# Prologue: zeroing of the node accumulator split over DMA, GpSimd and ScalarE, with the early loads moved between queues

A Trainium2 kernel in raw Bass, reviewed for correctness before it was run.

## The reference

~~~python
import numpy as np
import jax
import jax.numpy as jnp
def _softmax(x, axis=-1):
    return jax.nn.softmax(x, axis=axis)
def _gelu(x):
    return jax.nn.gelu(x, approximate=True)
def _silu(x):
    return jax.nn.silu(x)
def _sigmoid(x):
    return jax.nn.sigmoid(x)
def _layernorm(x, axis=-1, eps=1e-05):
    m = jnp.mean(x, axis=axis, keepdims=True)
    v = jnp.var(x, axis=axis, keepdims=True)
    return (x - m) / jnp.sqrt(v + eps)
def _scatter_add(tgt, idx, src, axis=0):
    return tgt.at[idx].add(src)
def _segment_sum(src, seg, n):
    return jax.ops.segment_sum(src, seg, n)
kernel_name = 'mk_gnn_preln_d1_gnn_r32_4bff94'
def setup_inputs(seed: int=0):
    np.random.seed(seed)
    _w = jnp.asarray
    def _rec_inputs():
        import jax
        import jax.numpy as jnp
        _gk = jax.random.key(seed)
        x = -1.686e-05 + 1 * jax.random.normal(jax.random.fold_in(_gk, 1), (3125, 160), jnp.float32)
        _s = jax.random.randint(jax.random.fold_in(_gk, 2), (25000,), 0, 3125, jnp.int32)
        _d = jax.random.randint(jax.random.fold_in(_gk, 3), (25000,), 0, 3125, jnp.int32)
        _loop = jnp.arange(3125, dtype=jnp.int32)
        src = jnp.concatenate([_s, _d, _loop])
        dst = jnp.concatenate([_d, _s, _loop])
        _o = jnp.argsort(dst, stable=True)
        src = src[_o]
        dst = dst[_o]
        edge_attr_4 = -0.000107899 + 1.00008 * jax.random.normal(jax.random.fold_in(_gk, 11), (53125, 4), jnp.float32)
        edge_attr_8 = jax.random.uniform(jax.random.fold_in(_gk, 12), (53125, 8), jnp.float32, 0.0, 1)
        return (x, src, dst, edge_attr_4, edge_attr_8)
    x, src, dst, edge_attr_4, edge_attr_8 = _rec_inputs()
    def _L0_gnn_setup():
        import jax, jax.numpy as jnp
        import numpy as np
        N = 50000
        E = 25000
        MUL0 = 64
        MUL1 = 32
        NB = 8
        HID = 64
        WNUM = MUL0 + MUL0 + MUL1 + MUL1
        D_IN = MUL0 + 3 * MUL1
        AVG_DEG = E / N
        key = jax.random.key(seed)
        ks = jax.random.split(key, 16)
        p = lambda i, s: jax.random.normal(ks[i], s, jnp.float32)
        return {'node_features': p(0, (N, D_IN)), 'edge_sh': p(1, (E, 4)), 'edge_embed': jax.random.uniform(ks[2], (E, NB), jnp.float32), 'W1_s': p(3, (MUL0, MUL0)), 'W1_v': p(4, (MUL1, MUL1)), 'fc_w1': p(5, (NB, HID)), 'fc_b1': jnp.zeros((HID,), jnp.float32), 'fc_w2': p(6, (HID, WNUM)) * 0.1, 'fc_b2': jnp.zeros((WNUM,), jnp.float32), 'W2_s': p(7, (96, 96)), 'W2_v': p(8, (96, MUL1)), 'Wsc_s': p(9, (MUL0, 96)), 'Wsc_v': p(10, (MUL1, MUL1)), 'edge_index': jax.random.randint(ks[11], (2, E), 0, N)}
    _L0_gnn_all = _L0_gnn_setup()
    _L0_gnn_in = {k: v for k, v in _L0_gnn_all.items() if k in ('W1_s', 'W1_v', 'fc_w1', 'fc_b1', 'fc_w2', 'fc_b2', 'W2_s', 'W2_v', 'Wsc_s', 'Wsc_v')}
    del _L0_gnn_all
    return {'x': x, 'src': src, 'dst': dst, 'edge_attr_4': edge_attr_4, 'edge_attr_8': edge_attr_8, 'L0_gnn_W1_s': _L0_gnn_in['W1_s'], 'L0_gnn_W1_v': _L0_gnn_in['W1_v'], 'L0_gnn_fc_w1': _L0_gnn_in['fc_w1'], 'L0_gnn_fc_b1': _L0_gnn_in['fc_b1'], 'L0_gnn_fc_w2': _L0_gnn_in['fc_w2'], 'L0_gnn_fc_b2': _L0_gnn_in['fc_b2'], 'L0_gnn_W2_s': _L0_gnn_in['W2_s'], 'L0_gnn_W2_v': _L0_gnn_in['W2_v'], 'L0_gnn_Wsc_s': _L0_gnn_in['Wsc_s'], 'L0_gnn_Wsc_v': _L0_gnn_in['Wsc_v']}
def reference(x, src, dst, edge_attr_4, edge_attr_8, L0_gnn_W1_s, L0_gnn_W1_v, L0_gnn_fc_w1, L0_gnn_fc_b1, L0_gnn_fc_w2, L0_gnn_fc_b2, L0_gnn_W2_s, L0_gnn_W2_v, L0_gnn_Wsc_s, L0_gnn_Wsc_v):
    import jax
    import jax.numpy as jnp
    def _L0_gnn_ref(node_features, edge_sh, edge_embed, W1_s, W1_v, fc_w1, fc_b1, fc_w2, fc_b2, W2_s, W2_v, Wsc_s, Wsc_v, edge_index):
        import jax, jax.numpy as jnp
        import numpy as np
        N = 50000
        E = 25000
        MUL0 = 64
        MUL1 = 32
        NB = 8
        HID = 64
        WNUM = MUL0 + MUL0 + MUL1 + MUL1
        D_IN = MUL0 + 3 * MUL1
        AVG_DEG = E / N
        n = node_features.shape[0]
        s = node_features[:, :MUL0]
        v = node_features[:, MUL0:].reshape(n, MUL1, 3)
        xs = s @ W1_s / np.sqrt(MUL0)
        xv = jnp.einsum('nmc,mk->nkc', v, W1_v) / np.sqrt(MUL1)
        src, dst = (edge_index[0], edge_index[1])
        sh0 = edge_sh[:, 0]
        sh1 = edge_sh[:, 1:4]
        w = jax.nn.silu(edge_embed @ fc_w1 + fc_b1) @ fc_w2 + fc_b2
        w_ss = w[:, :MUL0]
        w_sv = w[:, MUL0:2 * MUL0]
        w_vs = w[:, 2 * MUL0:2 * MUL0 + MUL1]
        w_vv = w[:, 2 * MUL0 + MUL1:]
        xs_e = xs[src]
        xv_e = xv[src]
        m0_a = w_ss * xs_e * sh0[:, None]
        m1_a = (w_sv * xs_e)[:, :, None] * sh1[:, None, :]
        m1_b = w_vs[:, :, None] * xv_e * sh0[:, None, None]
        m0_b = w_vv * jnp.einsum('emc,ec->em', xv_e, sh1) / np.sqrt(3.0)
        msg = jnp.concatenate([m0_a, m0_b, m1_a.reshape(-1, MUL0 * 3), m1_b.reshape(-1, MUL1 * 3)], axis=1)
        agg = jax.ops.segment_sum(msg, dst, num_segments=n) / np.sqrt(AVG_DEG)
        agg_s = agg[:, :96]
        agg_v = agg[:, 96:].reshape(n, 96, 3)
        out_s = agg_s @ W2_s / np.sqrt(96.0)
        out_v = jnp.einsum('nmc,mk->nkc', agg_v, W2_v) / np.sqrt(96.0)
        out_s = out_s + s @ Wsc_s / np.sqrt(MUL0)
        out_v = out_v + jnp.einsum('nmc,mk->nkc', v, Wsc_v) / np.sqrt(MUL1)
        scalars = jax.nn.silu(out_s[:, :MUL0])
        gates = jax.nn.silu(out_s[:, MUL0:MUL0 + MUL1])
        gated = out_v * gates[:, :, None]
        feats = jnp.concatenate([scalars, gated.reshape(n, MUL1 * 3)], axis=1)
        return node_features + feats
    edge_index = jnp.stack([src, dst])
    h = jnp.maximum(_layernorm(x, axis=-1), 0.0)
    x = x + _L0_gnn_ref(h, edge_attr_4, edge_attr_8, L0_gnn_W1_s, L0_gnn_W1_v, L0_gnn_fc_w1, L0_gnn_fc_b1, L0_gnn_fc_w2, L0_gnn_fc_b2, L0_gnn_W2_s, L0_gnn_W2_v, L0_gnn_Wsc_s, L0_gnn_Wsc_v, edge_index)
    return x
_drawn_inputs = setup_inputs
def setup_inputs(seed=0):
    import zlib
    import numpy as np
    out = dict(_drawn_inputs(seed))
    spreads = {'L0_gnn_fc_b1': (0.0, 0.1), 'L0_gnn_fc_b2': (0.0, 0.1)}
    factors = {}
    for name, (base, spread) in spreads.items():
        noise = np.random.default_rng([zlib.crc32(name.encode()), seed]).standard_normal(out[name].shape)
        drawn = base * np.exp(spread * noise) if base else spread * noise
        out[name] = jnp.asarray(drawn.astype(out[name].dtype))
    for name, factor in factors.items():
        out[name] = (out[name] * factor).astype(out[name].dtype)
    return out
~~~

## The kernel before

This version passed the check below.

~~~python
from contextlib import ExitStack
import concourse.bass as bass
from concourse import mybir
F32 = mybir.dt.float32
I32 = mybir.dt.int32
ALU = mybir.AluOpType
ACT = mybir.ActivationFunctionType
AX = mybir.AxisListType
N = 3125
E = 53125
D = 160
S0, V0, NC = 64, 32, 3
VD = V0 * NC
NB, HID, WN = 8, 64, 192
TE = 128
QT = 4
NQ = -(-E // (TE * QT))
NT = NQ * QT
EP = NT * TE
SLOTS = 4
NI = NQ // SLOTS
WIN = 16
AC = 3
NTN = 125
NN = N // NTN
WIDE = 112
G = 5
NG = NN // G
LEAD = 3
EPS = 1e-5
ZERO_POOL = 4500
WARM_NODES = 17
WARM = 14
assert NI * SLOTS == NQ and NN * NTN == N and NG * G == NN and NI - LEAD == NN - 2
def build(nc, x, src_t, dst_t, dst_q, sh_t, emb_t, w1s, w1v, fc1, fb1, fc2, fb2, w2s, w2v, wscs, wscv, out):
    ctx = ExitStack()
    with ctx:
        def sb(name, shape, dt=F32):
            return ctx.enter_context(nc.sbuf_tensor(name, shape, dt))
        def sem(name):
            return ctx.enter_context(nc.semaphore(name))
        x_flat = sb("x_sb", [NTN, NN * D])
        z_flat = sb("z_sb", [NTN, NN * D])
        hT_flat = sb("hT", [VD, NN * 2 * NTN])
        x_sb = x_flat.rearrange("p (t d) -> p t d", d=D)
        z_sb = z_flat.rearrange("p (t d) -> p t d", d=D)
        hT = hT_flat.rearrange("p (t a n) -> p t a n", a=2, n=NTN)
        wo0 = sb("wo0", [128, 96 + V0])
        wo1 = sb("wo1", [128, 2 * V0])
        wo2 = sb("wo2", [128, 2 * V0])
        w_s = sb("w_s", [VD, 96 + S0])
        w_v = sb("w_v", [VD, 2, NC, V0])
        fc1_sb = sb("fc1_sb", [128, HID])
        emb = sb("emb", [128, SLOTS, QT * TE])
        fb1_sb = sb("fb1_sb", [HID, 1])
        fc2_sb = sb("fc2_sb", [128, WN])
        src_sb = sb("src_sb", [128, NT], I32)
        dstrel = sb("dstrel", [128, NT + QT])
        sh_sb = sb("sh_sb", [128, NT + QT, 4])
        iota = sb("iota", [128, WIN, 4])
        base = sb("base", [1, NT])
        base_i = sb("base_i", [1, NT], I32)
        widest_i = sb("widest_i", [1, 1], I32)
        agg = sb("agg", [128, (N + WIN) * AC])
        ps = ctx.enter_context(nc.psum_tensor("ps", [128, 8, 512], F32))
        table = nc.dram_tensor("table", [N, D], F32, kind="Internal").ap()
        dmin_d = nc.dram_tensor("dmin_d", [NQ, QT], F32, kind="Internal").ap()
        spread_d = nc.dram_tensor("spread_d", [NQ, QT], F32, kind="Internal").ap()
        agg_v = agg[:, 0:N * AC].rearrange("p (n c) -> p n c", c=AC)
        xv = x.rearrange("(t p) d -> p t d", p=NTN)
        tablev = table.rearrange("(t p) d -> p t d", p=NTN)
        def vec(ap):
            return ap.rearrange("p (m c) -> p c m", c=NC)
        hid = sb("hid", [128, 2, QT * TE])
        tmp = ctx.enter_context(ExitStack())
        def sbt(name, shape, dt=F32):
            return tmp.enter_context(nc.sbuf_tensor(name, shape, dt))
        ident = sbt("ident", [128, 128])
        zero = sbt("zero", [128, 1])
        eps = sbt("eps", [NTN, 1])
        root = sbt("root", [NTN, 1])
        prod = sbt("prod", [NTN, NN, D])
        stats = sbt("stats", [NTN, NN, 6])
        meanvar = sbt("meanvar", [NTN, NN, 2])
        rstd = sbt("rstd", [NTN, NN])
        nmr = sbt("nmr", [NTN, NN])
        w_v_in = sbt("w_v_in", [VD, 2, V0])
        own_c = sbt("own_c", [VD, NC])
        dst_sb = sbt("dst_sb", [128, NT], I32)
        minb = sbt("minb", [128, NT])
        dq = sbt("dq", [NQ, QT, TE], I32)
        dmin = sbt("dmin", [NQ, QT])
        dmax = sbt("dmax", [NQ, QT])
        spread = sbt("spread", [NQ, QT])
        qrow = sbt("qrow", [NQ, 1])
        early = sbt("early", [NQ, QT])
        spreadrow = sbt("spreadrow", [1, NT])
        widest = sbt("widest", [1, 1])
        s_x = [sem(f"s_x{g}") for g in range(NG)]
        s_idx, s_dq, s_wn, s_wo, s_oz = (sem("s_" + n) for n in ("idx", "dq", "wn", "wo", "oz"))
        s_pz, s_ident, s_iota, s_agg, s_zero = (sem("s_" + n) for n in ("pz", "ident", "iota", "agg", "zero"))
        s_stat, s_std, s_rstd, s_z, s_hT, s_hTsb = (sem("s_" + n) for n in ("stat", "std", "rstd", "z", "hT", "hTsb"))
        s_tstat = sem("s_tstat")
        s_prod, s_sb, s_tabw, s_scaled, s_dve = (
            sem("s_" + n) for n in ("prod", "sb", "tabw", "scaled", "dve"))
        s_mm, s_mmout, s_mmb, s_spread = (sem("s_" + n) for n in ("mm", "mmout", "mmb", "spread"))
        node_loads = [
            (w_s[0:S0, 0:96], wscs), (w_s[0:S0, 96:160], w1s),
            (w_v_in[:, 0, :], w1v.unsqueeze(1).broadcast_to([V0, NC, V0])),
            (w_v_in[:, 1, :], wscv.unsqueeze(1).broadcast_to([V0, NC, V0])),
        ]
        other_loads = [
            (fc1_sb[0:NB, :], fc1), (fb1_sb[:, :], fb1), (fc2_sb[0:HID, :], fc2), (fc2_sb[HID:HID + 1, :], fb2),
            (wo0[0:96, 0:96], w2s), (wo0[96:128, 96:128], w2v[S0:96, :]),
            (wo1[0:64, 0:V0], w2v[0:S0, :]), (wo1[64:128, V0:2 * V0], w2v[0:S0, :]),
            (wo2[0:64, V0:2 * V0], w2v[0:S0, :]), (wo2[64:96, 0:V0], w2v[S0:96, :]),
            (wo2[96:128, V0:2 * V0], w2v[S0:96, :]),
        ]
        stores = [(0, 6, 3), (6, 12, 6), (12, 18, 9), (18, 22, 11), (22, NN, 13)]
        TABLE_IN = 32 * len(stores)
        def hT_ps(t):
            return ps[0:VD, t % 4, 0:2 * NTN].rearrange("p (a n) -> p a n", a=2)
        def prod_ps(t):
            return ps[0:NTN, 4 + (t // 2) % 4, D * (t % 2):D * (t % 2) + D]
        def pair_ps(k):
            return ps[0:NTN, 4 + k % 4, 0:2 * D].rearrange("p (t d) -> p t d", d=D)
        with nc.Block() as block:
            @block.sync
            def _(sp):
                for g in range(NG):
                    for lo, hi in ((0, WIDE), (WIDE, NTN)):
                        sp.dma_start(x_sb[lo:hi, g * G:g * G + G, :], xv[lo:hi, g * G:g * G + G, :]).then_inc(s_x[g], 16)
                sp.dma_start(src_sb[:, :], src_t).then_inc(s_idx, 16)
                sp.dma_start(dst_sb[:, :], dst_t).then_inc(s_idx, 16)
                sp.dma_start(sh_sb[:, :, :], sh_t).then_inc(s_idx, 16)
                sp.wait_ge(s_oz, 1)
                for dst, w in other_loads:
                    sp.dma_start(dst, w).then_inc(s_wo, 16)
                for t0, t1, pairs in stores:
                    sp.wait_ge(s_sb, pairs)
                    for lo, hi in ((0, WIDE), (WIDE, NTN)):
                        sp.dma_start(tablev[lo:hi, t0:t1, :], prod[lo:hi, t0:t1, :]).then_inc(s_tabw, 16)
            @block.gpsimd
            def _(pool):
                nc.gpsimd.memset(ident[:, :], 0.0).then_inc(s_ident, 1)
                pool.wait_ge(s_ident, 1)
                nc.gpsimd.affine_select(out=ident[:, :], in_=ident[:, :], compare_op=ALU.not_equal, fill=1.0, base=0,
                                        pattern=[[-1, 128]], channel_multiplier=1).then_inc(s_ident, 1)
                nc.gpsimd.iota(qrow[:, :], pattern=[[0, 1]], base=0, channel_multiplier=NTN,
                               allow_small_or_imprecise_dtypes=True).then_inc(s_iota, 1)
                nc.gpsimd.memset(fc1_sb[:, :], 0.0)
                nc.gpsimd.memset(fc2_sb[:, :], 0.0)
                nc.gpsimd.memset(wo0[:, :], 0.0)
                nc.gpsimd.memset(wo1[:, :], 0.0)
                nc.gpsimd.memset(wo2[:, :], 0.0).then_inc(s_oz, 1)
                nc.gpsimd.memset(dstrel[:, NT:], 0.0)
                nc.gpsimd.iota(iota[:, :, :], pattern=[[1, WIN], [0, 4]], base=0, channel_multiplier=0,
                               allow_small_or_imprecise_dtypes=True).then_inc(s_iota, 1)
                nc.gpsimd.memset(hid[:, :, :], 1.0).then_inc(s_agg, 1)
                nc.gpsimd.memset(emb[:, :, :], 0.0).then_inc(s_agg, 1)
                pool.wait_ge(s_mm, 1)
                nc.gpsimd.dma_start(dmin_d, dmin[:, :]).then_inc(s_mmout, 16)
                nc.gpsimd.dma_start(spread_d, spread[:, :]).then_inc(s_mmout, 16)
                pool.wait_ge(s_mmout, 32)
                flat = dmin_d.rearrange("q t -> (q t)").unsqueeze(0)
                nc.gpsimd.dma_start(minb[:, :], flat.broadcast_to([128, NT])).then_inc(s_mmb, 16)
                nc.gpsimd.dma_start(base[:, :], flat).then_inc(s_mmb, 16)
                nc.gpsimd.dma_start(spreadrow[:, :], spread_d.rearrange("q t -> (q t)").unsqueeze(0)).then_inc(
                    s_mmb, 16)
                pool.wait_ge(s_spread, 1)
                nc.gpsimd.memset(agg[:, 0:ZERO_POOL], 0.0).then_inc(s_agg, 1)
                pool.wait_ge(s_iota, 2)
                pool.wait_ge(s_agg, 4)
            @block.scalar
            def _(act):
                act.dma_start(dq[:, :, :], dst_q).then_inc(s_dq, 16)
                for dst, w in node_loads:
                    act.dma_start(dst, w).then_inc(s_wn, 16)
                def h_columns(t):
                    act.wait_ge(s_hT, t + 1)
                    nc.scalar.activation(hT[:, t, :, :], hT_ps(t), ACT.Relu).then_inc(s_hTsb, 1)
                def products(k):
                    t1 = min(2 * k + 2, NN)
                    act.wait_ge(s_prod, t1)
                    nc.scalar.copy(prod[:, 2 * k:t1, :], pair_ps(k)[:, 0:t1 - 2 * k, :]).then_inc(s_sb, 1)
                def clear(lo, hi):
                    nc.scalar.copy(agg[:, lo:hi], zero[:, 0:1].broadcast_to([128, hi - lo])).then_inc(s_agg, 1)
                def std(g):
                    act.wait_ge(s_stat, g + 1)
                    sl = slice(g * G, g * G + G)
                    nc.scalar.activation(rstd[:, sl], meanvar[:, sl, 1], ACT.Sqrt, bias=eps[:, 0:1]).then_inc(s_std, 1)
                act.wait_ge(s_zero, 2)
                nc.scalar.activation(root[:, :], eps[:, :], ACT.Sqrt)
                std(0)
                for t in range(NN):
                    h_columns(t)
                    if t % G == 1 and t // G + 1 < NG:
                        std(t // G + 1)
                    if t % 2 == 1 and t >= 3:
                        products((t - 3) // 2)
                for k in range((NN - 3) // 2, (NN + 1) // 2):
                    products(k)
                clear(ZERO_POOL, (N + WIN) * AC)
                act.wait_ge(s_agg, 4)
            @block.vector
            def _(dve):
                chain = [0]
                def link(ins):
                    chain[0] += 1
                    ins.then_inc(s_dve, 1)
                    dve.wait_ge(s_dve, chain[0])
                def tile_stats(g):
                    dve.wait_ge(s_x[g], 32)
                    for t in range(g * G, g * G + G):
                        nc.vector.bn_stats(stats[:, t, :], x_sb[:, t, :]).then_inc(s_tstat, 1)
                def mean_and_variance(g):
                    dve.wait_ge(s_tstat, g * G + G)
                    for t in range(g * G, g * G + G):
                        ins = nc.vector.bn_aggr(meanvar[:, t, :], stats[:, t, :])
                    ins.then_inc(s_stat, 1)
                def scale_and_bias(g):
                    sl = slice(g * G, g * G + G)
                    dve.wait_ge(s_std, g + 1)
                    link(nc.vector.reciprocal(rstd[:, sl], rstd[:, sl]))
                    nc.vector.scalar_tensor_tensor(nmr[:, sl], meanvar[:, sl, 0], -1.0, rstd[:, sl],
                                                   ALU.mult, ALU.mult).then_inc(s_rstd, 1)
                    dve.wait_ge(s_rstd, g + 1)
                def normalised(g):
                    for t in range(g * G, g * G + G):
                        nc.vector.tensor_scalar(z_sb[:, t, :], x_sb[:, t, :], rstd[:, t:t + 1], nmr[:, t:t + 1],
                                                ALU.mult, ALU.add).then_inc(s_z, 1)
                def minima():
                    dve.wait_ge(s_dq, 16)
                    dve.wait_ge(s_iota, 1)
                    nc.vector.tensor_reduce(dmax[:, :], dq[:, :, :], AX.X, ALU.max)
                    link(nc.vector.tensor_reduce(dmin[:, :], dq[:, :, :], AX.X, ALU.min))
                    link(nc.vector.scalar_tensor_tensor(early[:, :], dmin[:, :], -float(SLOTS),
                                                        qrow[:, :].broadcast_to([NQ, QT]), ALU.mult, ALU.add))
                    nc.vector.tensor_tensor(spread[:, :], dmax[:, :], dmin[:, :], ALU.subtract)
                    link(nc.vector.tensor_scalar(early[:, :], early[:, :], float(NTN * (SLOTS * (LEAD - 1) - 2)), float(WIN),
                                                 ALU.is_gt, ALU.mult))
                    nc.vector.tensor_tensor(spread[:, :], spread[:, :], early[:, :], ALU.add).then_inc(s_mm, 1)
                def node_weights():
                    dve.wait_ge(s_wn, 16 * len(node_loads))
                    nc.vector.tensor_scalar_mul(w_s[0:S0, :], w_s[0:S0, :], a)
                    for k in range(2):
                        ins = nc.vector.scalar_tensor_tensor(
                            w_v[:, k, :, :], w_v_in[:, k, :].unsqueeze(1).broadcast_to([VD, NC, V0]), b,
                            own_c[:, :].unsqueeze(2).broadcast_to([VD, NC, V0]), ALU.mult, ALU.mult)
                    ins.then_inc(s_scaled, 1)
                def output_weights():
                    dve.wait_ge(s_wo, 16 * len(other_loads))
                    for ap, k in ((wo0[0:64, :], c), (wo0[64:96, :], c * 3.0 ** -0.5), (wo0[96:128, :], c), (wo1[:, :], c),
                                  (wo2[:, :], c)):
                        nc.vector.tensor_scalar_mul(ap, ap, k)
                def windows():
                    dve.wait_ge(s_idx, 48)
                    dve.wait_ge(s_mmb, 48)
                    link(nc.vector.scalar_tensor_tensor(dstrel[:, 0:NT], dst_sb[:, :], float(WIN), minb[:, :],
                                                        ALU.add, ALU.subtract))
                    nc.vector.tensor_scalar_add(base[:, :], base[:, :], -float(WIN))
                    link(nc.vector.tensor_reduce(widest[:, :], spreadrow[:, :], AX.X, ALU.max))
                    nc.vector.tensor_scalar_add(widest_i[:, :], widest[:, :], 1.0).then_inc(s_spread, 1)
                    dve.wait_ge(s_spread, 1)
                nc.vector.memset(zero[:, :], 0.0).then_inc(s_zero, 1)
                nc.vector.memset(eps[:, :], EPS).then_inc(s_zero, 1)
                nc.vector.memset(ps[64:96, 0:4, 0:2 * NTN], 0.0).then_inc(s_pz, 1)
                nc.vector.memset(w_s[S0:VD, :], 0.0)
                a, b, c = S0 ** -0.5, V0 ** -0.5, (2.0 / 96.0) ** 0.5
                dve.wait_ge(s_ident, 2)
                link(nc.vector.tensor_reduce(own_c[:, :], ident[0:VD, 0:VD].rearrange("p (m c) -> p c m", c=NC),
                                             AX.X, ALU.add))
                tile_stats(0)
                mean_and_variance(0)
                scale_and_bias(0)
                normalised(0)
                node_weights()
                tile_stats(1)
                mean_and_variance(1)
                for g in range(1, NG):
                    if g + 1 < NG:
                        tile_stats(g + 1)
                    scale_and_bias(g)
                    normalised(g)
                    if g + 1 < NG:
                        mean_and_variance(g + 1)
                    if g == 1:
                        minima()
                output_weights()
                windows()
            @block.tensor
            def _(pe):
                pe.wait_ge(s_ident, 2)
                for _ in range(WARM_NODES):
                    nc.tensor.matmul(ps[:, 7, 0:128], ident[:, :], ident[:, :], start=True, stop=True)
                pe.wait_ge(s_pz, 1)
                for t in range(NN + 2):
                    if t < NN:
                        pe.wait_ge(s_z, t + 1)
                        if t >= 4:
                            pe.wait_ge(s_hTsb, t - 3)
                        nc.tensor.transpose(hT_ps(t)[0:S0, 0, :], z_sb[:, t, 0:S0], ident[0:NTN, 0:NTN])
                        nc.tensor.transpose(hT_ps(t)[:, 1, :], z_sb[:, t, S0:D],
                                            ident[0:NTN, 0:NTN]).then_inc(s_hT, 1)
                    if t >= 2:
                        u = t - 2
                        if u == 0:
                            pe.wait_ge(s_scaled, 1)
                        pe.wait_ge(s_hTsb, u + 1)
                        if u >= 8:
                            pe.wait_ge(s_sb, u // 2 - 3)
                        nc.tensor.matmul(prod_ps(u)[:, 0:S0], hT[:, u, 0, :], w_s[:, 96:96 + S0],
                                         start=True, stop=True)
                        nc.tensor.matmul(prod_ps(u)[:, S0:D], hT[:, u, 1, :], w_v[:, 0, :, :].rearrange("p c k -> p (c k)"),
                                         start=True, stop=True).then_inc(s_prod, 1)
        tmp.close()
        gath = sb("gath", [128, SLOTS, QT, D])
        P = sb("P", [128, 2, QT, 2 * D])
        S = sb("S", [128, 2, QT, WIN, 4])
        aggT = sb("aggT", [128, AC, NTN])
        hTt = sb("hTt", [VD, 2, NTN])
        gates = [sb(f"gates{k}", [NTN, V0]) for k in range(3)]
        xh = [sb(f"xh{k}", [NTN, D]) for k in range(3)]
        res = [sb(f"res{k}", [NTN, D]) for k in range(3)]
        p_emb = [sem(f"p_emb{u}") for u in range(SLOTS)]
        p_gath = [sem(f"p_gath{u}") for u in range(SLOTS)]
        p_last = [sem(f"p_last{j}") for j in range(QT)]
        p_hidps, p_hid, p_w, p_prod, p_S, p_out, p_agg, p_win = (
            sem("p_" + n) for n in ("hidps", "hid", "w", "prod", "S", "out", "agg", "win"))
        n_cols, n_ps, n_act, n_xh, n_gate, n_res, n_out = (
            sem("n_" + n) for n in ("cols", "ps", "act", "xh", "gate", "res", "out"))
        pass_sems = p_emb + p_gath + p_last + [p_hidps, p_hid, p_w, p_prod, p_S, p_out, p_agg, p_win,
                                      n_cols, n_ps, n_act, n_xh, n_gate, n_res, n_out]
        hid_ps = ps[0:HID, 0, :]
        def w_ps(u):
            return ps[:, 2 + 2 * (u % 2):4 + 2 * (u % 2), :].rearrange("p b (j w) -> p (b j) w", j=2)
        def out_ps(u):
            return ps[:, 6 + u % 2, 0:QT * WIN * AC].rearrange("p (j n c) -> p j n c", j=QT, c=AC)
        def last_ps(j):
            return ps[:, (7, 0, 2, 3)[j], 0:WIN * AC].rearrange("p (n c) -> p n c", c=AC)
        o_ps = [ps[0:NTN, 1, 0:WN], ps[0:NTN, 1, 0:WN], ps[0:NTN, 6, 0:WN]]
        def of(t):
            return 0 if not isinstance(t, int) or t < NN - 2 else t - (NN - 3)
        end = nc.values_load(widest_i[0:1, 0:1], min_val=1, max_val=N + WIN,
                             skip_runtime_bounds_check_because="dst lies in [0, N)")
        def passes():
            with nc.Block() as block:
                @block.sync
                def _(sp):
                    def step(i, u):
                        q = i * SLOTS + u
                        if not (isinstance(i, int) and i == 0):
                            sp.wait_ge(p_hidps, q - SLOTS + 1)
                        sp.dma_start(emb[0:NB, u, :],
                                     emb_t[:, bass.ds(q * (QT * TE), QT * TE)]).then_inc(p_emb[u], 16)
                    def store(t):
                        sp.wait_ge(n_res, t + 1)
                        sp.dma_start(out[bass.ds(t * NTN, NTN), :], res[of(t)][:, :]).then_inc(n_out, 16)
                    for i in range(LEAD + 1):
                        for u in range(SLOTS):
                            step(i, u)
                    with sp.Fori(LEAD + 1, NI) as i:
                        for u in range(SLOTS):
                            step(i, u)
                            if u == 1:
                                store(i - LEAD - 1)
                    store(NN - 3)
                    store(NN - 2)
                    sp.wait_ge(n_res, NN)
                    sp.dma_start(out[N - NTN:N - NTN + WIDE, :], res[2][0:WIDE, :]).then_inc(n_out, 16)
                    sp.wait_ge(n_out, 16 * NN + 16)
                @block.gpsimd
                def _(pool):
                    pool.wait_ge(s_tabw, TABLE_IN)
                    for q in range(NQ):
                        u = q % SLOTS
                        if q >= SLOTS:
                            pool.wait_ge(p_prod, q - SLOTS + 1)
                        for j in range(QT):
                            t = q * QT + j
                            landed = p_gath[u] if q < NQ - 1 else p_last[j]
                            nc.gpsimd.indirect_dma_start(
                                gath[:, u, j, :], None, table,
                                bass.IndirectOffsetOnAxis(ap=src_sb[:, t:t + 1], axis=0)).then_inc(landed, 16)
                    for u in range(SLOTS):
                        pool.wait_ge(p_gath[u], (NI - u // (SLOTS - 1)) * (16 * QT))
                    for j in range(QT):
                        pool.wait_ge(p_last[j], 16)
                @block.scalar
                def _(act):
                    def node_columns(t, added):
                        act.wait_ge(p_agg, added)
                        if not (isinstance(t, int) and t == 0):
                            act.wait_ge(n_ps, t)
                        nc.scalar.copy(aggT[:, :, :], agg[:, bass.ds(t * (NTN * AC), NTN * AC)].rearrange(
                            "p (n c) -> p c n", c=AC))
                        nc.scalar.copy(hTt.rearrange("p a n -> p (a n)"),
                                       hT_flat[:, bass.ds(t * (2 * NTN), 2 * NTN)]).then_inc(n_cols, 1)
                    def node_tile(t):
                        k = of(t)
                        act.wait_ge(n_ps, t + 1)
                        if not (isinstance(t, int) and (t == 0 or k)):
                            act.wait_ge(n_out, t * 16)
                        nc.scalar.activation(gates[k][:, :], o_ps[k][:, S0:96], ACT.Silu)
                        nc.scalar.activation(res[k][:, 0:S0], o_ps[k][:, 0:S0], ACT.Silu).then_inc(n_act, 1)
                    def step(i, u, tile=None):
                        q = i * SLOTS + u
                        act.wait_ge(p_hidps, q + 1)
                        if not (isinstance(i, int) and q < 2):
                            act.wait_ge(p_w, q - 1)
                        nc.scalar.activation(hid[0:HID, u % 2, :], hid_ps, ACT.Silu, bias=fb1_sb[:, 0:1]).then_inc(p_hid, 1)
                        if tile is not None and u == 0:
                            node_columns(tile, q * QT - 2 * QT)
                        if tile is not None and u == 1:
                            node_tile(tile)
                    for i in range(LEAD + 1):
                        for u in range(SLOTS):
                            step(i, u, i - LEAD if i >= LEAD else None)
                    with act.Fori(LEAD + 1, NI) as i:
                        for u in range(SLOTS):
                            step(i, u, i - LEAD)
                    node_columns(NN - 2, (NQ - 2) * QT)
                    node_tile(NN - 2)
                    node_tile(NN - 1)
                    act.wait_ge(n_res, NN)
                    act.dma_start(out[N - NTN + WIDE:N, :], res[2][WIDE:NTN, :]).then_inc(n_out, 16)
                @block.vector
                def _(dve):
                    nc.vector.tensor_scalar_add(dstrel[:, 0:NT], dstrel[:, 0:NT], -float(WIN))
                    nc.vector.tensor_scalar(base[:, :], base[:, :], float(WIN), float(N - 1),
                                            ALU.add, ALU.min).then_inc(p_win, 1)
                    dve.wait_ge(p_win, 1)
                    nc.vector.tensor_scalar_mul(base_i[:, :], base[:, :], float(AC)).then_inc(p_win, 1)
                    dve.wait_ge(p_win, 2)
                    def selector(q, u, j):
                        t = q * QT + j
                        return nc.vector.scalar_tensor_tensor(
                            S[:, u % 2, j, :, :], iota[:, :, :], dstrel[:, bass.ds(t, 1)],
                            sh_sb[:, bass.ds(t, 1), :].broadcast_to([128, WIN, 4]), ALU.is_equal, ALU.mult)
                    def products(i, q, u):
                        dve.wait_ge(p_gath[u], (i + 1) * (16 * QT))
                        dve.wait_ge(p_w, q + 1)
                        w, g = w_ps(u), gath[:, u, :, :]
                        xs = g[:, :, 0:S0].unsqueeze(2).broadcast_to([128, QT, 2, S0])
                        xvec = g[:, :, S0:D].rearrange("p j (c m) -> p j c m", c=NC)
                        pu = P[:, u % 2, :, :]
                        nc.vector.tensor_tensor(pu[:, :, 0:128].rearrange("p j (a m) -> p j a m", a=2),
                                                w[:, :, 0:128].rearrange("p j (a m) -> p j a m", a=2), xs, ALU.mult)
                        for a in range(2):
                            lo = 128 + VD * a
                            wv = w[:, :, 128 + V0 * a:128 + V0 * (a + 1)].unsqueeze(2).broadcast_to([128, QT, NC, V0])
                            ins = nc.vector.tensor_tensor(
                                pu[:, :, lo:lo + VD].rearrange("p j (c m) -> p j c m", c=NC), wv, xvec, ALU.mult)
                        ins.then_inc(p_prod, 1)
                    def last_products(j):
                        u = SLOTS - 1
                        dve.wait_ge(p_last[j], 16)
                        dve.wait_ge(p_w, NQ)
                        w, g, pj = w_ps(u)[:, j, :], gath[:, u, j, :], P[:, u % 2, j, :]
                        nc.vector.tensor_tensor(
                            pj[:, 0:128].rearrange("p (a m) -> p a m", a=2),
                            w[:, 0:128].rearrange("p (a m) -> p a m", a=2),
                            g[:, 0:S0].unsqueeze(1).broadcast_to([128, 2, S0]), ALU.mult)
                        for a in range(2):
                            lo = 128 + VD * a
                            wv = w[:, 128 + V0 * a:128 + V0 * (a + 1)].unsqueeze(1).broadcast_to([128, NC, V0])
                            ins = nc.vector.tensor_tensor(pj[:, lo:lo + VD].rearrange("p (c m) -> p c m", c=NC), wv,
                                                          g[:, S0:D].rearrange("p (c m) -> p c m", c=NC), ALU.mult)
                        ins.then_inc(p_prod, 1)
                    def columns(q):
                        return nc.values_load_multi_w_load_instructions(
                            base_i[0:1, bass.ds(q * QT, QT)], engines=[mybir.EngineType.DVE], min_val=0,
                            max_val=(N - 1) * AC, skip_runtime_bounds_check_because="base is clamped to [0, N)")[1]
                    def add_windows(q, u, cols, more=True):
                        dve.wait_ge(p_out, q + 1)
                        for j in range(QT):
                            if more:
                                selector(q + 2, u, j).then_inc(p_S, 1)
                            if not (isinstance(q, int) and q == 0 and j == 0):
                                dve.wait_ge(p_agg, q * QT + j)
                            a = agg[:, bass.ds(cols[j], WIN * AC)]
                            nc.vector.tensor_tensor(a, ps[:, 6 + u % 2, j * WIN * AC:(j + 1) * WIN * AC], a,
                                                    ALU.add).then_inc(p_agg, 1)
                    def last_add(j, col):
                        dve.wait_ge(p_out, NQ + j)
                        dve.wait_ge(p_agg, NT - QT + j)
                        a = agg[:, bass.ds(col, WIN * AC)]
                        nc.vector.tensor_tensor(a, last_ps(j).rearrange("p n c -> p (n c)"), a, ALU.add).then_inc(p_agg, 1)
                    def with_input(t):
                        if not (isinstance(t, int) and (t == 0 or of(t))):
                            dve.wait_ge(n_res, t)
                        nc.vector.scalar_tensor_tensor(xh[of(t)][:, :], z_flat[:, bass.ds(t * D, D)], 0.0,
                                                       x_flat[:, bass.ds(t * D, D)], ALU.max, ALU.add).then_inc(n_xh, 1)
                    def gated(t):
                        dve.wait_ge(n_act, t + 1)
                        g = gates[of(t)][:, :].unsqueeze(1).broadcast_to([NTN, NC, V0])
                        v = o_ps[of(t)][:, 96:192].rearrange("p (c m) -> p c m", c=NC)
                        nc.vector.tensor_tensor(vec(res[of(t)][:, S0:D]), v, g, ALU.mult).then_inc(n_gate, 1)
                    def residual(t):
                        dve.wait_ge(n_xh, t + 1)
                        dve.wait_ge(n_gate, t + 1)
                        r = res[of(t)][:, :]
                        nc.vector.tensor_tensor(r, r, xh[of(t)][:, :], ALU.add).then_inc(n_res, 1)
                    def step(i, u, tile=None):
                        q = i * SLOTS + u
                        if isinstance(i, int) and q < 2:
                            for j in range(QT):
                                selector(q, u, j).then_inc(p_S, 1)
                        else:
                            cols = columns(q - 2)
                            if tile is not None and u == 0:
                                dve.wait_ge(n_cols, tile + 1)
                            add_windows(q - 2, u, cols)
                        if isinstance(i, int) and q == NQ - 1:
                            return last(tile)
                        products(i, q, u)
                        if tile is not None:
                            if u == 1:
                                with_input(tile)
                            if u == 2:
                                gated(tile)
                            if u == 3:
                                residual(tile)
                    def last(tile):
                        residual(tile)
                        with_input(NN - 2)
                        with_input(NN - 1)
                        last_products(0)
                        last_products(1)
                        cols, rest = columns(NQ - 2), columns(NQ - 1)
                        dve.wait_ge(n_cols, NN - 1)
                        add_windows(NQ - 2, SLOTS - 2, cols, more=False)
                        last_products(2)
                        last_products(3)
                        for j in range(QT):
                            last_add(j, rest[j])
                        gated(NN - 2)
                        residual(NN - 2)
                        gated(NN - 1)
                        residual(NN - 1)
                    for i in range(LEAD + 1):
                        for u in range(SLOTS):
                            step(i, u, i - LEAD if i >= LEAD else None)
                    with dve.Fori(LEAD + 1, NI - 1) as i:
                        for u in range(SLOTS):
                            step(i, u, i - LEAD)
                    for u in range(SLOTS):
                        step(NI - 1, u, NI - 1 - LEAD)
                    dve.wait_ge(p_agg, NT)
                @block.tensor
                def _(pe):
                    def hidden(i, q, u):
                        pe.wait_ge(p_emb[u], (i + 1) * 16)
                        if not (isinstance(q, int) and q < 1):
                            pe.wait_ge(p_hid, q)
                        nc.tensor.matmul(hid_ps, fc1_sb[:, :], emb[:, u, :], start=True,
                                         stop=True).then_inc(p_hidps, 1)
                    def weights(q, u):
                        pe.wait_ge(p_hid, q + 1)
                        if not (isinstance(q, int) and q < 2):
                            pe.wait_ge(p_prod, q - 1)
                        for j in range(QT):
                            ins = nc.tensor.matmul(w_ps(u)[:, j, 0:WN], hid[:, u % 2, j * TE:(j + 1) * TE],
                                                   fc2_sb[:, :], start=True, stop=True)
                        ins.then_inc(p_w, 1)
                    def put(oj, b, cols, w, sj, comps):
                        nc.tensor.matmul(oj[32 * b:32 * b + 32, :, cols], w, sj[:, :, comps],
                                         start=True, stop=True, tile_position=(0, 32 * b))
                    def scatter_tile(pj, sj, oj):
                        vs, vv = pj[:, 128:128 + VD], pj[:, 128 + VD:128 + 2 * VD]
                        for b in range(2):
                            x0 = pj[:, 32 * b:32 * b + 32]
                            x1 = pj[:, 64 + 32 * b:96 + 32 * b]
                            put(oj, b, slice(0, 1), x0, sj, slice(0, 1))
                            put(oj, b, slice(1, 3), x1, sj, slice(1, 4, 2))
                            put(oj, 2 + b, slice(1, 2), x1, sj, slice(2, 3))
                        put(oj, 3, slice(0, 1), vs[:, 0:32], sj, slice(0, 1))
                        put(oj, 2, slice(2, 3), vs[:, 32:64], sj, slice(0, 1))
                        put(oj, 3, slice(2, 3), vs[:, 64:96], sj, slice(0, 1))
                        for c in range(NC):
                            ins = nc.tensor.matmul(oj[64:96, :, 0], vv[:, V0 * c:V0 * (c + 1)], sj[:, :, 1 + c],
                                                   start=(c == 0), stop=(c == NC - 1), tile_position=(0, 64))
                        return ins
                    def scatter(q, u):
                        pe.wait_ge(p_prod, q + 1)
                        pe.wait_ge(p_S, q * QT + QT)
                        if not (isinstance(q, int) and q < 2):
                            pe.wait_ge(p_agg, q * QT - QT)
                        for j in range(QT):
                            ins = scatter_tile(P[:, u % 2, j, :], S[:, u % 2, j, :, :], out_ps(u)[:, j, :, :])
                        ins.then_inc(p_out, 1)
                    def last_scatter(j):
                        u = SLOTS - 1
                        pe.wait_ge(p_prod, NQ + j)
                        if j == 0:
                            pe.wait_ge(p_S, NT)
                            pe.wait_ge(p_agg, NT - 2 * QT)
                        if j == 1:
                            pe.wait_ge(p_hid, NQ)
                        scatter_tile(P[:, u % 2, j, :], S[:, u % 2, j, :, :], last_ps(j)).then_inc(p_out, 1)
                    def own_part(o, h0, h1):
                        nc.tensor.matmul(o[:, 0:96], h0, w_s[:, 0:96], start=True, stop=False, skip_group_check=True)
                        nc.tensor.matmul(o[:, 96:192], h1, w_v[:, 1, :, :].rearrange("p c k -> p (c k)"),
                                         start=False, stop=False, skip_group_check=True)
                    def sums_part(o, sums):
                        nc.tensor.matmul(o[:, 0:128], sums[0], wo0[:, :], start=False, stop=False, skip_group_check=True)
                        nc.tensor.matmul(o[:, 128:192], sums[2], wo2[:, :], start=False, stop=False,
                                         skip_group_check=True)
                        nc.tensor.matmul(o[:, 96:160], sums[1], wo1[:, :], start=False, stop=True,
                                         skip_group_check=True).then_inc(n_ps, 1)
                    def node_tile(t):
                        pe.wait_ge(n_cols, t + 1)
                        if not (isinstance(t, int) and t == 0):
                            pe.wait_ge(n_gate, t)
                        own_part(o_ps[0], hTt[:, 0, :], hTt[:, 1, :])
                        sums_part(o_ps[0], [aggT[:, k, :] for k in range(AC)])
                    def step(i, u, tile=None):
                        q = i * SLOTS + u
                        first = isinstance(i, int) and i == 0
                        hidden(i, q, u)
                        if not (first and u < 1):
                            weights(q - 1, u - 1)
                        if not (first and u < 2):
                            scatter(q - 2, u)
                        if tile is not None and u == 1:
                            node_tile(tile)
                    def warm(n, bank):
                        for _ in range(n):
                            nc.tensor.matmul(ps[:, bank, 0:WN], fc2_sb[:, 0:128], fc2_sb[:, :], start=True, stop=True)
                    for i in range(LEAD + 1):
                        for u in range(SLOTS):
                            if i == 0 and u == 2:
                                warm(WARM, 1)
                            step(i, u, i - LEAD if i >= LEAD else None)
                    with pe.Fori(LEAD + 1, NI) as i:
                        for u in range(SLOTS):
                            step(i, u, i - LEAD)
                    weights(NQ - 1, SLOTS - 1)
                    scatter(NQ - 2, 0)
                    node_tile(NN - 2)
                    last_scatter(0)
                    last_scatter(1)
                    pe.wait_ge(p_agg, NT - QT)
                    own_part(o_ps[2], hT[:, NN - 1, 0, :], hT[:, NN - 1, 1, :])
                    last_scatter(2)
                    last_scatter(3)
                    pe.wait_ge(p_agg, NT)
                    sums_part(o_ps[2], [agg_v[:, N - NTN:N, k] for k in range(AC)])
            nums = [s.num for s in pass_sems]
            assert max(nums) - min(nums) + 1 == len(nums)
            nc.gpsimd.dma_reset(range(min(nums), max(nums) + 1))
            nc.gpsimd.sem_clear(range(min(nums), max(nums) + 1))
            nc.all_engine_barrier()
        with nc.Fori(0, end, WIN):
            passes()
def kernel(**inputs):
    import numpy as np
    import concourse.bacc as bacc
    from concourse.bass_utils import run_bass_kernel_spmd as run
    a = {k: np.asarray(v) for k, v in inputs.items()}
    pad = EP - E
    src = np.pad(a["src"], (0, pad), mode="edge")
    dst = np.pad(a["dst"], (0, pad), mode="edge")
    sh = np.pad(a["edge_attr_4"], ((0, pad + QT * TE), (0, 0)))
    emb = np.pad(a["edge_attr_8"], ((0, pad), (0, 0)))
    p = "L0_gnn_"
    arrays = {
        "x": a["x"],
        "src_t": src.reshape(NT, TE).T,
        "dst_t": dst.reshape(NT, TE).T,
        "dst_q": dst.reshape(NQ, QT, TE),
        "sh_t": sh.reshape(NT + QT, TE, 4).transpose(1, 0, 2),
        "emb_t": emb.T,
        "w1s": a[p + "W1_s"], "w1v": a[p + "W1_v"],
        "fc1": a[p + "fc_w1"], "fb1": a[p + "fc_b1"][:, None],
        "fc2": a[p + "fc_w2"], "fb2": a[p + "fc_b2"][None, :],
        "w2s": a[p + "W2_s"], "w2v": a[p + "W2_v"],
        "wscs": a[p + "Wsc_s"], "wscv": a[p + "Wsc_v"],
    }
    arrays = {k: np.ascontiguousarray(v) for k, v in arrays.items()}
    nc = bacc.Bacc("TRN2", target_bir_lowering=False, num_devices=1)
    aps = [nc.dram_tensor(k, v.shape, mybir.dt.from_np(v.dtype), kind="ExternalInput").ap() for k, v in arrays.items()]
    o = nc.dram_tensor("out", (N, D), F32, kind="ExternalOutput").ap()
    build(nc, *aps, o)
    r = run(nc, [arrays], core_ids=[0])
    return r.results[0]["out"]
~~~

## The change

The change shortens the prologue by sharing out the clearing of `agg`. The sync queue copies zeros from the freshly cleared `emb` into the first 4096 columns, GpSimd clears the middle part after the window minima are known, and ScalarE clears the tail. Each part reports on its own semaphore. The load of `dq` moves to the sync queue, and ScalarE issues its warm-up `Sqrt` before the weight loads.

~~~diff
--- before.py
+++ after.py
@@ -27,9 +27,9 @@
 G = 5
 NG = NN // G
 LEAD = 3
 EPS = 1e-5
-ZERO_POOL = 4500
+ZERO_DMA, ZERO_POOL = 4096, 6800
 WARM_NODES = 17
 WARM = 14
 assert NI * SLOTS == NQ and NN * NTN == N and NG * G == NN and NI - LEAD == NN - 2
 def build(nc, x, src_t, dst_t, dst_q, sh_t, emb_t, w1s, w1v, fc1, fb1, fc2, fb2, w2s, w2v, wscs, wscv, out):
@@ -97,9 +97,10 @@
         spreadrow = sbt("spreadrow", [1, NT])
         widest = sbt("widest", [1, 1])
         s_x = [sem(f"s_x{g}") for g in range(NG)]
         s_idx, s_dq, s_wn, s_wo, s_oz = (sem("s_" + n) for n in ("idx", "dq", "wn", "wo", "oz"))
-        s_pz, s_ident, s_iota, s_agg, s_zero = (sem("s_" + n) for n in ("pz", "ident", "iota", "agg", "zero"))
+        s_pz, s_ident, s_iota, s_agg, s_zero, s_clear, s_cact = (
+            sem("s_" + n) for n in ("pz", "ident", "iota", "agg", "zero", "clear", "cact"))
         s_stat, s_std, s_rstd, s_z, s_hT, s_hTsb = (sem("s_" + n) for n in ("stat", "std", "rstd", "z", "hT", "hTsb"))
         s_tstat = sem("s_tstat")
         s_prod, s_sb, s_tabw, s_scaled, s_dve = (
             sem("s_" + n) for n in ("prod", "sb", "tabw", "scaled", "dve"))
@@ -129,11 +130,16 @@
             def _(sp):
                 for g in range(NG):
                     for lo, hi in ((0, WIDE), (WIDE, NTN)):
                         sp.dma_start(x_sb[lo:hi, g * G:g * G + G, :], xv[lo:hi, g * G:g * G + G, :]).then_inc(s_x[g], 16)
+                sp.dma_start(dq[:, :, :], dst_q).then_inc(s_dq, 16)
                 sp.dma_start(src_sb[:, :], src_t).then_inc(s_idx, 16)
                 sp.dma_start(dst_sb[:, :], dst_t).then_inc(s_idx, 16)
                 sp.dma_start(sh_sb[:, :, :], sh_t).then_inc(s_idx, 16)
+                sp.wait_ge(s_agg, 2)
+                zeros = emb.rearrange("p u e -> p (u e)")
+                for lo in range(0, ZERO_DMA, SLOTS * QT * TE):
+                    sp.dma_start(agg[:, lo:lo + SLOTS * QT * TE], zeros).then_inc(s_clear, 16)
                 sp.wait_ge(s_oz, 1)
                 for dst, w in other_loads:
                     sp.dma_start(dst, w).then_inc(s_wo, 16)
                 for t0, t1, pairs in stores:
@@ -167,14 +173,16 @@
                 nc.gpsimd.dma_start(base[:, :], flat).then_inc(s_mmb, 16)
                 nc.gpsimd.dma_start(spreadrow[:, :], spread_d.rearrange("q t -> (q t)").unsqueeze(0)).then_inc(
                     s_mmb, 16)
                 pool.wait_ge(s_spread, 1)
-                nc.gpsimd.memset(agg[:, 0:ZERO_POOL], 0.0).then_inc(s_agg, 1)
+                nc.gpsimd.memset(agg[:, ZERO_DMA:ZERO_POOL], 0.0).then_inc(s_agg, 1)
                 pool.wait_ge(s_iota, 2)
-                pool.wait_ge(s_agg, 4)
+                pool.wait_ge(s_agg, 3)
+                pool.wait_ge(s_clear, 16 * (ZERO_DMA // (SLOTS * QT * TE)))
             @block.scalar
             def _(act):
-                act.dma_start(dq[:, :, :], dst_q).then_inc(s_dq, 16)
+                act.wait_ge(s_zero, 2)
+                nc.scalar.activation(root[:, :], eps[:, :], ACT.Sqrt)
                 for dst, w in node_loads:
                     act.dma_start(dst, w).then_inc(s_wn, 16)
                 def h_columns(t):
                     act.wait_ge(s_hT, t + 1)
@@ -183,15 +191,13 @@
                     t1 = min(2 * k + 2, NN)
                     act.wait_ge(s_prod, t1)
                     nc.scalar.copy(prod[:, 2 * k:t1, :], pair_ps(k)[:, 0:t1 - 2 * k, :]).then_inc(s_sb, 1)
                 def clear(lo, hi):
-                    nc.scalar.copy(agg[:, lo:hi], zero[:, 0:1].broadcast_to([128, hi - lo])).then_inc(s_agg, 1)
+                    nc.scalar.copy(agg[:, lo:hi], zero[:, 0:1].broadcast_to([128, hi - lo])).then_inc(s_cact, 1)
                 def std(g):
                     act.wait_ge(s_stat, g + 1)
                     sl = slice(g * G, g * G + G)
                     nc.scalar.activation(rstd[:, sl], meanvar[:, sl, 1], ACT.Sqrt, bias=eps[:, 0:1]).then_inc(s_std, 1)
-                act.wait_ge(s_zero, 2)
-                nc.scalar.activation(root[:, :], eps[:, :], ACT.Sqrt)
                 std(0)
                 for t in range(NN):
                     h_columns(t)
                     if t % G == 1 and t // G + 1 < NG:
@@ -200,9 +206,9 @@
                         products((t - 3) // 2)
                 for k in range((NN - 3) // 2, (NN + 1) // 2):
                     products(k)
                 clear(ZERO_POOL, (N + WIN) * AC)
-                act.wait_ge(s_agg, 4)
+                act.wait_ge(s_cact, 1)
             @block.vector
             def _(dve):
                 chain = [0]
                 def link(ins):
~~~

## The check

The check is the build for the chip, then a run in the instruction-level simulator with its race detector on. The run must end, and the outputs must be finite and agree with the reference within bounds. The ways it can end:

A. it passes
B. a data race: two accesses to the same memory (SBUF, PSUM or DRAM) that nothing orders, a PSUM bank conflict among them
C. a semaphore race: a wait that different increments can meet, or an increment or clear that is not ordered with a wait and can change what the wait sees
D. deadlock or hang: instructions wait on each other for ever, whether the build finds the cycle, the simulator stops, or the run times out
E. NaN or inf turns up in an output or on the way
F. wrong values: finite, but they differ from the reference by more than the check allows
G. a read of memory that was never written or still holds another tile's data, or an access out of bounds
H. the build refuses the kernel: no space, an operand or instruction that the hardware rules do not allow, or a check of the builder such as low-precision accumulation
I. the chip stops the program with an error

## The review, before the run

**Coverage of `agg`.** The row is `(N + WIN) * AC` = 3141 × 3 = 9423 columns.
- The DMA loop steps by `SLOTS * QT * TE` = 2048, so it runs for lo = 0 and 2048 and writes 0..4095.
- GpSimd writes `agg[:, ZERO_DMA:ZERO_POOL]`, which is 4096..6799.
- ScalarE runs `clear(ZERO_POOL, (N + WIN) * AC)`, which is 6800..9422.
- No gap and no overlap remains, so the three writers need no order among themselves.

**Source of the zeros (least trusted place).** `zeros` is `emb` viewed as [128, 2048], the same shape as each destination slice.
- `emb` is written by a GpSimd memset that makes the second increment of `s_agg`. The first is the memset of `hid`.
- The DMAs follow `sp.wait_ge(s_agg, 2)`. All three increments of `s_agg` now come from GpSimd in program order, and the third is the `agg` memset. Value 2 therefore always means that `emb` is clear.
- The third increment can only raise a value already reached. `s_iota` is used the same way in the version that passed: DVE waits for 1, GpSimd makes 2.

**Reuse of `emb` and first use of `agg`.**
- The passes overwrite `emb[0:NB, u, :]` from the sync queue, so both zero copies must have finished reading by then.
- GpSimd ends with `pool.wait_ge(s_clear, 16 * (ZERO_DMA // (SLOTS * QT * TE)))` = 32. Two DMAs of 16 give exactly the full total, so partial completions cannot satisfy it.
- The end of the block then joins the engines. The old version already relied on that join: every engine loads `widest_i`. The same join covers the later reads of `agg` by DVE and ScalarE.

**Semaphore counts.**
- `s_agg`: 3 increments, final wait 3. The old wait for 4 is gone from both GpSimd and ScalarE.
- `s_cact`: 1 increment, wait 1.
- `s_dq`: one DMA, wait 16, now issued from sync.
- ScalarE no longer waits for the GpSimd memsets, but GpSimd itself waits for them before the block ends.
- Two new semaphores are allocated before the pass group. The pass group is still allocated in one run, so the contiguity assert and the `sem_clear` range should hold. The total is 33 + 27 = 60.

**Deadlock.**
- Sync now stops on `s_agg` ≥ 2 before the output weights and table stores. GpSimd reaches that increment before its first outside wait, `pool.wait_ge(s_mm, 1)`.
- `dq` is issued ahead of the stop, so `minima()` and `s_mm` can proceed.
- ScalarE now waits for `s_zero` ≥ 2 before `node_loads`. DVE makes those increments in its first two instructions, with no wait before them.
- `node_weights()` needs `s_wn` = 64, and the four loads still give it.

**Hardware rules.** An SBUF-to-SBUF copy from sync, with no cast or transpose, is a plain HWDGE transfer. It has 128 partitions and 8 KiB contiguous rows. No access touches PSUM.

**Lifetimes.** `agg` and `emb` live in `ctx`, outside `tmp`, so closing `tmp` cannot alias the new transfers. `dq` and `zero` are in `tmp`. Their last uses finish before the join, through `s_dq` and DVE for the first and `s_cact` for the second.

**Initialisation and numerics.** The memset covers all 128 partitions and all 2048 columns of `emb` with fp32 zero, so no unwritten byte is copied. The arithmetic is unchanged.

**Node loads.** They write `w_s[0:S0, ...]` and `w_v_in`. The DVE memset covers `w_s[S0:VD, :]`, which is other partitions, so delaying the loads creates no overlap.

Chances: A 93%, B 2%, C 2%, D 1%, E 0.3%, F 0.5%, G 0.4%, H 0.6%, I 0.2%.

Forecast: A

## The result

The version passed the check. It also gave the right result on a Trainium2 chip.

## An earlier try

An earlier version of this change failed with a semaphore race:

~~~text
SemaphoreRace: Activation (I-219) increments semaphore 113:s_agg from 3 to 4 and is not ordered after SP (I-67)'s wait for it >= 2, which can be met by Pool (I-111) (incremented it to 1), Pool (I-112) (incremented it to 2) and also by Pool (I-111) (incremented it to 1) and this update: on hardware the wait may pass after either.
~~~

From that version to this one:

~~~diff
--- before.py
+++ after.py
@@ -98,8 +98,8 @@
         widest = sbt("widest", [1, 1])
         s_x = [sem(f"s_x{g}") for g in range(NG)]
         s_idx, s_dq, s_wn, s_wo, s_oz = (sem("s_" + n) for n in ("idx", "dq", "wn", "wo", "oz"))
-        s_pz, s_ident, s_iota, s_agg, s_zero, s_clear = (
-            sem("s_" + n) for n in ("pz", "ident", "iota", "agg", "zero", "clear"))
+        s_pz, s_ident, s_iota, s_agg, s_zero, s_clear, s_cact = (
+            sem("s_" + n) for n in ("pz", "ident", "iota", "agg", "zero", "clear", "cact"))
         s_stat, s_std, s_rstd, s_z, s_hT, s_hTsb = (sem("s_" + n) for n in ("stat", "std", "rstd", "z", "hT", "hTsb"))
         s_tstat = sem("s_tstat")
         s_prod, s_sb, s_tabw, s_scaled, s_dve = (
@@ -176,7 +176,7 @@
                 pool.wait_ge(s_spread, 1)
                 nc.gpsimd.memset(agg[:, ZERO_DMA:ZERO_POOL], 0.0).then_inc(s_agg, 1)
                 pool.wait_ge(s_iota, 2)
-                pool.wait_ge(s_agg, 4)
+                pool.wait_ge(s_agg, 3)
                 pool.wait_ge(s_clear, 16 * (ZERO_DMA // (SLOTS * QT * TE)))
             @block.scalar
             def _(act):
@@ -192,7 +192,7 @@
                     act.wait_ge(s_prod, t1)
                     nc.scalar.copy(prod[:, 2 * k:t1, :], pair_ps(k)[:, 0:t1 - 2 * k, :]).then_inc(s_sb, 1)
                 def clear(lo, hi):
-                    nc.scalar.copy(agg[:, lo:hi], zero[:, 0:1].broadcast_to([128, hi - lo])).then_inc(s_agg, 1)
+                    nc.scalar.copy(agg[:, lo:hi], zero[:, 0:1].broadcast_to([128, hi - lo])).then_inc(s_cact, 1)
                 def std(g):
                     act.wait_ge(s_stat, g + 1)
                     sl = slice(g * G, g * G + G)
@@ -207,7 +207,7 @@
                 for k in range((NN - 3) // 2, (NN + 1) // 2):
                     products(k)
                 clear(ZERO_POOL, (N + WIN) * AC)
-                act.wait_ge(s_agg, 4)
+                act.wait_ge(s_cact, 1)
             @block.vector
             def _(dve):
                 chain = [0]
~~~

## Which parts matter

Each of these was run through the same check:

- the change without its part at lines 133 to 136 (from `sp.dma_start(src_sb[:, :], src_t).then_inc(s_idx, 16)`) of the kernel before: deadlocked ("DeadlockException: Deadlock detected! / simulate(): machine quiescent with 17 timeline(s) still parked — deadlock: /   core 0 I-110: parked on SemWait { wait: SyncWait { sync_type: semaphore, id: 129, ant_name: Some("s_mm"), wait_mode: sem_ge_imm, wait_value: Some(1), wait_reg: None }, receive_overhead_ns: 8 }")
- the change without its part at lines 171 to 176 (from `nc.gpsimd.memset(agg[:, 0:ZERO_POOL], 0.0).then_inc(s_agg, 1)`) of the kernel before: failed with a data race ("RaceCondition: Single-core race (core 0) / WRITE(dq) without proper synchronization with prior op WRITE(dq) that updates s_dq to 16, but this WRITE only waited on s_dq >= 0. Both are SDMA packets (numbered per (queue, engine) ring, over the whole run, in the order their producers registered them): prior is packets on HWDGE queue of Activation (qActDynamicHW) engines 0,1,2,3,4,5,6,7,8,9,10,11,12 (#0 on engine 0); current is packets on HWDGE queue of SP (qSPDynamicHW) engines 0,1,2,3,4,5,6,7,8,9,10,11,12 (#10 on engine 0): different DMA queues, and nothing")
- the change without its part at lines 192 to 204 (from `act.wait_ge(s_zero, 2)`) of the kernel before: failed with a data race ("RaceCondition: Single-core race (core 0) / WRITE(root) without proper synchronization with prior op WRITE(root) which is Activation instruction #1, but this WRITE is only synchronized with Activation instructions through #0. / Prior Instruction I-128 : ACT Activation wait:S[s_zero]>=2 out=[dt.float32@root_set:[[1, 125], [1, 1]]] in=[dt.float32@eps_set:[[1, 125], [1, 1]], 0, 1, 0] func=ActivationFunctionType.Sqrt ")

## Why

**The semaphore under `sp.wait_ge(s_agg, 2)`.** The wait must mean that `emb` is clear.
- GpSimd makes the first increment with the memset of `hid` and the second with the memset of `emb`.
- The third comes from `nc.gpsimd.memset(agg[:, ZERO_DMA:ZERO_POOL], 0.0).then_inc(s_agg, 1)`, later in the same instruction stream. No other engine raises `s_agg` now, so 2 can only mean "hid and emb".

The earlier try decides this. There the ScalarE `clear` also incremented `s_agg`. The checker reported that the sync wait could be met by the first Pool increment plus the ScalarE update, so 2 no longer proved that `emb` had been cleared. The repair gives ScalarE its own `s_cact` and lowers the GpSimd wait from 4 to 3. A wait left at 4 would have only three increments to meet it.

**The three clears.** The loop copies 2048 columns at 0 and at 2048. GpSimd takes 4096 to 6799, and ScalarE takes 6800 to 9422, out of (3125 + 16) × 3 = 9423. A `ZERO_DMA` that is not a multiple of 2048 would break two things (not run). At 4500 the loop would make three copies and overlap the GpSimd range. The wait, which divides downwards, would still ask for 32.

**Reuse of `emb`.** The passes write `emb[0:NB, u, :]` from the sync queue, and sync never waits for `s_clear`. The order comes from GpSimd's `pool.wait_ge(s_clear, 16 * (ZERO_DMA // (SLOTS * QT * TE)))` followed by the end of the block. Two copies raise `s_clear` by 32 and the wait asks for 32. Taken by itself, a wait for 16 on two copies in flight could be met by parts of both (not run).

**The `dq` load.** It must be issued exactly once, from one queue.
- Without the part at lines 133 to 136 the run deadlocked on `s_mm`. In code order, GpSimd stops at `pool.wait_ge(s_mm, 1)` after its memsets. DVE raises `s_mm` only at the end of `minima()`, which begins with `dve.wait_ge(s_dq, 16)`. By the code, no load of `dq` is left to raise `s_dq`.
- Without the part at lines 171 to 176 both queues loaded `dq`, and the checker reported two unordered writes.

**The warm-up `Sqrt`.** Without the part at lines 192 to 204 it ran twice, and the two writes of `root` raced. The move is right only with the old lines removed.

**No new cycle.** Sync issues `dq`, then stops on `s_agg` ≥ 2. GpSimd makes that increment before `pool.wait_ge(s_mm, 1)`, and its only earlier wait is on its own `s_ident`. A wait for 3 would close a cycle (not run):
- sync would stop ahead of `other_loads`;
- GpSimd's third increment follows `pool.wait_ge(s_spread, 1)`;
- DVE raises `s_spread` in `windows()`, after `output_weights()` has waited for those same loads.

**What is not settled.** Each left-out part mixes several edits, and the tool printed only one fault for each. No run isolates the column ranges, the `s_clear` wait or the effect of the block's end. That the end of the block joins the engines is inferred from the code and the pass.

## On a chip

The version also gave the right result on a Trainium2 chip, but that report does not show how far the two zero copies, which share `s_clear`, overlapped there. The DMA page of the Trainium skill says that completion increments from different DMA engines arrive separately and that only the full count proves the data has landed. By the code the wait asks for the full 32, so that risk is closed by counting and not by timing.

## The review in hindsight

The forecast was right. The deciding step was "All three increments of `s_agg` now come from GpSimd in program order, and the third is the `agg` memset. Value 2 therefore always means that `emb` is clear." That is the property the earlier try lacked, and the review also placed its least trust there. It backed the step with `s_iota`, which the passing version already used in the same way.

The counts of `s_clear`, the column ranges and the single `dq` load were all worked out from lines. The `dq` point matches the deadlock seen when the sync part was left out.

One step rested on less: "The end of the block then joins the engines." The review supported it by pointing at older uses such as `widest_i`, not at a line that makes the join. The pass agrees with it, but no run isolates it.

## What to carry to other kernels

When a new wait is added on a semaphore that already exists, list every engine that increments it and ask whether another mix of increments can reach the same value. If a second engine can contribute early, give it its own semaphore and correct every total that counted it, as `s_cact` does here. When a load or an instruction moves between queues, check that exactly one copy remains: here none gave a deadlock and two gave a race. When several DMAs in flight together share a semaphore, wait for the full total of all of them.
